# A change to a kernel

A Trainium2 kernel in Tile. Each change is traced through the code before it is run; then its result is given, and at the end why.

## The inputs

From the reference program:

~~~python
kernel_name = 'mk_gnn_ffn_d1_gnn_r8_0ffe34'
~~~

The reference program's inputs, by name, type and shape:

~~~text
x: float32 [6250, 256]
src: int32 [100000]
dst: int32 [100000]
L0_gnn_W: float32 [256, 256]
L0_gnn_att_src: float32 [8, 32]
L0_gnn_att_dst: float32 [8, 32]
L0_gnn_bias: float32 [256]
L0_gnn_ln_scale: float32 [256]
L0_gnn_ln_bias: float32 [256]
L0_ffn_W_gat: float32 [256, 16]
L0_ffn_att_src: float32 [4, 4]
L0_ffn_att_dst: float32 [4, 4]
L0_ffn_b_gat: float32 [16]
L0_ffn_ln_gamma: float32 [16]
L0_ffn_ln_beta: float32 [16]
L0_ffn_W1: float32 [4, 256, 512]
L0_ffn_b1: float32 [4, 512]
L0_ffn_W2: float32 [4, 512, 256]
L0_ffn_b2: float32 [4, 256]
L0_ffn_edge_index: int32 [2, 131072]
~~~

## The kernel

This version passes the check below. Parts that the changes do not touch are left out, as marked.

~~~python
import math
from contextlib import ExitStack
import concourse.bass as bass
import concourse.tile as tile
from concourse import mybir
from concourse._compat import with_exitstack
from concourse.masks import make_identity
F32 = mybir.dt.float32
F16 = mybir.dt.float16
BF = mybir.dt.bfloat16
I32 = mybir.dt.int32
I16 = mybir.dt.int16
AF = mybir.ActivationFunctionType
OP = mybir.AluOpType
AX = mybir.AxisListType
P = 128
N = 6250
NT = 49
D = 256
BIG = 1.0e30
OOB = 1048576.0
EPS = 1e-5
WS = 256.0
TB = 7
HOLD = 44
ZP = 3
KP = 35
KM = 2
KT = 1
BT = 4,12,16,17
NS = 20
YA = 4
XD = 0
XB = 7
YG = 5
SB = 3
NB = 4
NBB = 3
YBB = 5
LE = 3
SF = 16
LP = 6
LB = 0
PST = 1
GP = 7
ZLAG = 2
FAR = 64
S0 = 80
SG = 20
RG = 30
EG = 2, 0
EF = 1, 0
def raw(t, off, ap):
    return bass.AP(tensor=t.tensor, offset=t.offset + off, ap=ap)
def ioff(ap):
    return bass.IndirectOffsetOnAxis(ap=ap, axis=0)
class Phase:
    def __init__(self, name, nch, heads, ch, ends, cut=None, split=False):
# ... lines 59 to 67 left out
        self.split = split
        self.cut = nch if cut is None else cut
        self.groups, self.tiles = [], []
        for lo, hi in ((0, self.cut), (self.cut, nch)):
            c0 = lo
            while c0 < hi:
                n = self.g if hi - c0 > ends[0] * self.g else self.g // 2 if hi - c0 > ends[1] * self.g else self.g // 4
                n = min(n - c0 % n, hi - c0)
                self.groups.append((c0, n))
                c0 += n
            n = ((hi - lo - 1) % 127 + 32) // 32 * 32 - 1 if hi - lo > 127 else hi - lo
            while lo < hi:
                self.tiles.append((lo, min(n, hi - lo)))
                lo += n
                n = 127
        self.q7 = len(self.tiles)
        self.nm = sum(c0 < self.cut for c0, _ in self.tiles)
class K:
    def __init__(self, ctx, tc, a, out):
        self.ctx, self.tc, self.nc, self.a, self.out = ctx, tc, tc.nc, a, out
        self.const = ctx.enter_context(tc.tile_pool(name="const", bufs=1))
        self.dram = ctx.enter_context(tc.tile_pool(name="dram", bufs=1, space=bass.MemoryType.DRAM))
        self.misc = ctx.enter_context(tc.tile_pool(name="misc", bufs=3, space=bass.MemoryType.PSUM))
    def ps(self, name="m"):
        return self.misc.tile([P, 512], F32, tag="misc", name=name)
    def constants(self):
        nc, c = self.nc, self.const
        nc.scalar.preload_act_table_set("natural_log_exp_and_others")
        self.ident = c.tile([P, P], F32, name="ident")
        make_identity(nc, self.ident)
        self.iota = c.tile([P, P], F32, name="iota")
        nc.gpsimd.iota(self.iota, pattern=[[1, P]], base=0, channel_multiplier=0,
                       allow_small_or_imprecise_dtypes=True)
        self.iota_b = c.tile([P, P], BF, name="iota_b")
        nc.vector.tensor_copy(self.iota_b, self.iota)
        self.diff = diff = self.ec.tile([P, P], F32, name="diff")
        nc.gpsimd.iota(diff, pattern=[[1, P]], base=0, channel_multiplier=-1,
                       allow_small_or_imprecise_dtypes=True)
        self.sd = self.ec.tile([P, 2, P], BF, name="sd")
        self.su = self.ec.tile([P, 2, P], F32, name="su")
        for t, i, v in ((self.sd, 0, 1), (self.sd, 1, 1 - P), (self.su, 0, -1), (self.su, 1, P - 1)):
            nc.vector.tensor_scalar(t[:, i, :], diff, float(v), None, op0=OP.is_equal)
        self.node = c.tile([P, 2, NT], F32, name="node")
        nc.gpsimd.iota(self.node, pattern=[[FAR * P, 2], [P, NT]], base=0, channel_multiplier=1,
                       allow_small_or_imprecise_dtypes=True)
        self.iota16 = self.ec.tile([P, SB * P], I16, name="iota16")
        nc.gpsimd.iota(self.iota16, pattern=[[1, SB * P]], base=0, channel_multiplier=0)
        self.crow = self.ec.tile([8, P], F32, name="crows")
        nc.gpsimd.iota(self.crow, pattern=[[P, P]], base=-P, channel_multiplier=P * P,
                       allow_small_or_imprecise_dtypes=True)
        self.plus = c.tile([P, 1], F32, name="plus1")
        nc.vector.memset(self.plus, 1.0)
        self.none = c.tile([P, 1], F32, name="minus1")
        nc.vector.memset(self.none, -1.0)
    def expander(self, ph, tmp):
        nc = self.nc
        w = P * ph.h
        t = tmp.tile([P, P, ph.h], F32, tag="S0", name=f"expf{ph.n}")
        nc.gpsimd.iota(t, pattern=[[1, P], [0, ph.h]], base=0, channel_multiplier=-1,
                       allow_small_or_imprecise_dtypes=True)
        ph.exp = ph.pool.tile([P, w], BF, name=f"exp{ph.n}")
        nc.vector.tensor_scalar(ph.exp, t.rearrange("p a b -> p (a b)"), 0.0, None, op0=OP.is_equal)
    def structure(self, ph, dstf, srcf, tmp):
        nc, c, q = self.nc, self.const, ph.q
        n = ph.n
        if ph.split:
            ph.start = self.starts_matmul(ph, dstf, tmp)
        else:
            ph.start = self.starts_gather(ph, dstf, tmp)
        iota_q = self.iota[:, None, :].to_broadcast([P, q, P])
        iss = tmp.tile([P, q, P], F32, tag="S5", name=f"iss{n}")
        nc.vector.tensor_tensor(iss[:, :, 1:], dstf[:, :, 1:], dstf[:, :, : P - 1], op=OP.not_equal)
        nc.vector.memset(iss[:, :, 0:1], 1.0)
        ph.pen = ph.pool.tile([P, q, P + 1], BF, name=f"pen{n}")
# ... lines 142 to 144 left out
        seg = tmp.tile([P, q, P], F32, tag="S1", name=f"seg{n}")
        for i in range(q):
            nc.vector.tensor_tensor_scan(seg[:, i, :], iss[:, i, :], iss[:, i, :], 0.0, OP.max, OP.max)
        if ph.split:
            ph.segT = ph.pool.tile([P, q * P], BF, name=f"segT{n}")
        ph.srcT = ph.pool.tile([P, q * P], I32, name=f"srcT{n}")
        for src, dst in ((srcf, ph.srcT),) + (((seg, ph.segT),) if ph.split else ()):
            for i0 in range(0, q, 4):
                m = min(4, q - i0)
                pt = self.psr.tile([P, 512], F32, tag="srt", name="trn")
# ... lines 155 to 158 left out
        cols = tmp.tile([P, 3, q], F32, tag="cols", name=f"cols{n}")
# ... lines 160 to 162 left out
        ph.hidx = ph.pool.tile([P, q], I32, name=f"hidx{n}")
        nc.vector.tensor_scalar(ph.hidx, dstf[:, :, 0], float(N - 1), None, op0=OP.min)
        st, pn = ph.start(0)
        ph.ne = c.tile([P, NT], F32, name=f"ne{n}")
        nc.vector.tensor_tensor(ph.ne, pn[:, :NT], st[:, :NT], op=OP.is_gt)
        ph.aidx = c.tile([P, NT], I32, name=f"aidx{n}")
        nc.vector.tensor_tensor(ph.aidx, st[:, :NT], ph.ne, op=OP.mult)
        ph.used = c.tile([P, 1], I32, name=f"used{n}")
        nc.vector.tensor_copy(ph.used, st[:, NT - 1:NT])
        nc.vector.scalar_tensor_tensor(st[:, :NT], ph.ne, -OOB, st[:, :NT], op0=OP.mult, op1=OP.add)
        ph.zidx = ph.pool.tile([P, NT], I32, name=f"zidx{n}")
        nc.vector.tensor_scalar(ph.zidx, st[:, :NT], OOB, None, op0=OP.add)
        if ph.split:
            st, pn = ph.start(1)
            ph.mult = c.tile([P, NT], F32, name=f"mult{n}")
# ... lines 178 to 180 left out
    def squares(self, ph, tmp):
        nc, q, n = self.nc, ph.q, ph.n
        ph.SQ = self.dram.tile([5, q * P * P], BF, name=f"SQ{n}")
        def parts(x, hi, lo, m, tag):
            i = tmp.tile(m, I32, tag=tag[0], name="sqi")
            j = tmp.tile(m, I32, tag=tag[1], name="sqj")
            nc.vector.tensor_tensor(i, x, x, op=OP.mult)
            nc.vector.tensor_single_scalar(j, i, P - 1, op=OP.bitwise_and)
            nc.scalar.copy(lo, j)
            nc.vector.tensor_single_scalar(i, i, 16383 - (P - 1), op=OP.bitwise_and)
            nc.scalar.copy(hi, i)
        rq = [tmp.tile([P, q, P], BF, tag=t, name=f"rq{n}") for t in ("S0", "S2", "S5", "efsrc")]
# ... lines 193 to 197 left out
        row = tmp.tile([1, 5, P], BF, tag="cnt", name=f"sqr{n}")
# ... lines 199 to 201 left out
        rd = self.dram.tile([5, P], BF, name=f"sqd{n}")
        nc.sync.dma_start(rd.rearrange("(o s) e -> o s e", o=1), row)
        ph.sqr = ph.pool.tile([5, P], BF, name=f"sqc{n}")
        nc.sync.dma_start(ph.sqr, rd)
    def starts_matmul(self, ph, dstf, tmp):
        nc, q, n = self.nc, ph.q, ph.n
        hl = tmp.tile([P, q, 2, P], BF, tag="S2", name=f"hl{n}")
        di = tmp.tile([P, q, P], I32, tag="S3", name=f"di{n}")
        d2 = tmp.tile([P, q, P], I32, tag="S4", name=f"dj{n}")
# ... lines 211 to 215 left out
        rd = tmp.tile([P, q, 2, P + 1], BF, tag="S0", name=f"rd{n}")
        nc.vector.memset(rd[:, :, 0, 0:1], 1.0)
        nc.vector.memset(rd[:, :, 1, 0:1], 0.0)
        for i in range(q):
            pr = self.psr.tile([P, 512], F32, tag="srt", name="prev")
# ... lines 221 to 228 left out
    def starts_gather(self, ph, dstf, tmp):
        nc, q, n = self.nc, ph.q, ph.n
        rows = self.dram.tile([q * P, P], F32, name=f"dst{n}")
        nc.sync.dma_start(rows.rearrange("(q p) e -> p q e", p=P), dstf)
        hi = tmp.tile([P, 2, q], I32, tag="c7", name=f"hi{n}")
        hb = tmp.tile([P, 2, q], BF, name=f"hb{n}")
# ... lines 235 to 238 left out
        ol = tmp.tile([P, q, P], BF, tag="S2", name=f"ol{n}")
        oh = tmp.tile([P, q, NT], BF, tag="S4", name=f"oh{n}")
# ... lines 241 to 243 left out
        ph_ = self.pst.tile([P, 512], F32, tag="pst", name="hist")
        for i in range(q):
            nc.tensor.matmul(ph_[:, :NT], lhsT=ol[:, i, :], rhs=oh[:, i, :], start=(i == 0), stop=(i == q - 1))
        hs = tmp.tile([P, 2, NT], F32, tag="none", name=f"hs{n}")
        nc.vector.tensor_copy(hs[:, 0, :], ph_[:, :NT])
        up = tmp.tile([P, 2, P], F32, tag="S0", name=f"up{n}")
        nc.vector.memset(up[:, 0, :], 1.0)
        nc.vector.tensor_scalar(up[:, 1, :], self.diff, 0.0, None, op0=OP.is_gt)
        pc = self.pst.tile([P, 512], F32, tag="pst", name="smaller")
        for j in range(2):
            nc.tensor.matmul(pc[:, j * NT:(j + 1) * NT], lhsT=up[:, j, :], rhs=hs[:, 0, :], start=True, stop=True)
        ct = tmp.tile([P, 2, NT], F32, tag="less", name=f"ct{n}")
# ... lines 256 to 260 left out
        ci = tmp.tile([P, NT], I32, tag="zh", name=f"ci{n}")
        nc.vector.tensor_copy(ci, ct[:, 1, :])
        st = tmp.tile([P, NT + 1], F32, tag="st", name=f"st{n}")
        nc.vector.memset(st[:, NT:], 0.0)
        cnt = tmp.tile([P, NT], F32, tag="cnt", name=f"cnt{n}")
        for k in range(NT):
            r = tmp.tile([P, P], F32, tag="ind", name="crows", bufs=16)
# ... lines 268 to 273 left out
    def successors(self, st):
        nc = self.nc
        pn = self.psr.tile([P, 512], F32, tag="srt", name="next")
        nc.tensor.matmul(pn[:, :NT], lhsT=self.su[:, 0, :], rhs=st[:, :NT], start=True, stop=False)
        nc.tensor.matmul(pn[:, :NT], lhsT=self.su[:, 1, :], rhs=st[:, 1:], start=False, stop=True)
        return pn
    def starts(self, ph, half, rd, dstf, tmp):
        nc, q, n = self.nc, ph.q, f"{ph.n}{half}"
        st = tmp.tile([P, NT + 1], F32, tag="st", name=f"st{n}")
        nc.vector.memset(st[:, NT:], 0.0)
        cnt = tmp.tile([P, NT], F32, tag="cnt", name=f"cnt{n}")
        for k0 in range(0, NT, SB):
            m = min(SB, NT - k0)
            ind = [tmp.tile([P, SB * P], BF, tag="ind", name=f"ind{n}", bufs=16) for _ in range(q)]
# ... lines 288 to 290 left out
            pr = (self.psr.tile([P, 512], F32, tag="srt", name="rows") if k0 // SB % 2 else
                  self.pst.tile([P, 512], F32, tag="pst", name="rows"))
# ... lines 293 to 298 left out
            for j in range(m):
                less = tmp.tile([P, P], F32, tag="less", name="less")
# ... lines 301 to 307 left out
    def chains(self, ph, cols, tmp):
        nc, c, q, n = self.nc, self.const, ph.q, ph.n
        L = q * P
        W = L + 4
        hd = self.dram.tile([3, W], F32, name=f"hd{n}")
        for i in range(3):
            nc.sync.dma_start(raw(hd, i * W + 2, [[1, P], [P, q]]), cols[:, i, :])
        padding = tmp.tile([1, 3, 2], F32, tag="padding", name=f"padding{n}")
# ... lines 316 to 319 left out
        h3 = tmp.tile([q, 3, P], F32, tag="S2", name=f"h3{n}")
        l3 = tmp.tile([q, 3, P], F32, tag="S3", name=f"l3{n}")
        sl = tmp.tile([q, 2, P], F32, tag="S4", name=f"sl{n}")
# ... lines 323 to 334 left out
        crow = tmp.tile([q, P], F32, tag="S5", name=f"crow{n}")
# ... lines 336 to 340 left out
        sd = self.dram.tile([q, 2, P], F32, name=f"sd{n}")
        nc.sync.dma_start(sd, sl)
        srow = [tmp.tile([1, L], F32, tag=f"S{i}", name=f"srow{i}{n}") for i in range(2)]
# ... lines 344 to 347 left out
        LP = ph.tiles[-1][0] + P + 1
        WP = max(LP, L) + 1
        hvd = self.dram.tile([3, WP], F32, name=f"hvd{n}")
# ... lines 351 to 353 left out
        none = tmp.tile([1, 3, WP - L], F32, tag="none", name=f"none{n}")
# ... lines 355 to 359 left out
        c7 = tmp.tile([P, 3, ph.q7], F32, tag="c7", name=f"c7{n}")
        hrow = tmp.tile([P, ph.q7, P], F32, tag="S0", name=f"hrow{n}")
        runs = []
        for i, (c0, _) in enumerate(ph.tiles):
            if runs and c0 == ph.tiles[i - 1][0] + 127:
                runs[-1][1] += 1
            else:
                runs.append([i, 1])
        for lo, m in runs:
            o = ph.tiles[lo][0]
# ... lines 370 to 382 left out
        ph.gidx = ph.pool.tile([P, ph.q7], I32, name=f"gidx{n}")
        ph.sidx = ph.pool.tile([P, ph.q7], I32, name=f"sidx{n}")
        nc.vector.tensor_copy(ph.gidx, c7[:, 1, :])
        nc.vector.tensor_copy(ph.sidx, c7[:, 2, :])
        hvr = tmp.tile([P, ph.q7], F32, tag="hvr", name=f"hvr{n}")
        nc.vector.scalar_tensor_tensor(hvr, c7[:, 0, :], 0.0, c7[:, 0, :], op0=OP.is_ge, op1=OP.add)
        nc.vector.tensor_scalar(hvr, hvr, 1.0, None, op0=OP.subtract)
        ph.L = ph.pool.tile([P, ph.q7, P], F32, name=f"L{n}")
        nc.vector.tensor_tensor(ph.L, hrow, hvr[:, :, None].to_broadcast([P, ph.q7, P]), op=OP.is_equal)
        ph.pc = ph.pool.tile([ph.h, ph.q7, P + 1], BF, name=f"pc{n}")
# ... lines 393 to 398 left out
    def zinit(self, ph, tmp):
        nc = self.nc
        rows = ph.nch * P
        ph.Z = self.dram.tile([rows, ph.h], F32, name=f"Z{ph.n}")
        ph.Zh = self.dram.tile([ph.q * P, ph.h], F32, name=f"Zh{ph.n}")
        ph.P = self.dram.tile([rows, ph.w2], F32, name=f"P{ph.n}")
        tot = rows * ph.h // P
        big = tmp.tile([P, 512], F32, tag="S4", name="bigneg")
# ... lines 407 to 411 left out
    def pinit(self, ph, tmp, anchors):
        nc = self.nc
        zc = tmp.tile([P, 512], F32, name="zeros")
        nc.vector.memset(zc, 0.0)
        tot = (ph.nch - ph.cut) * ph.w2
        zp = ph.P[ph.cut * P:, :].rearrange("(p a) w -> p (a w)", p=P)
        for i, o in enumerate(range(0, tot, 512)):
            m = min(512, tot - o)
            with self.tc.issue_after(anchors[i % len(anchors)][1]):
                nc.scalar.dma_start(zp[:, o:o + m], zc[:, :m])
    def zfill(self, ph, adst, ks, before):
        nc = self.nc
        for k in ks:
            s = nc.gpsimd.indirect_dma_start(
                out=ph.Z[:, :], out_offset=ioff(ph.zidx[:, k:k + 1]), in_=adst[:, k, :],
                in_offset=None, bounds_check=ph.nch * P - 1, oob_is_err=False)
            for o in before:
                self.tc.declare_no_dep(s.ins, o.ins, reason="rows of other nodes")
            before.append(s)
    def zheads(self, ph, adtab, tmp):
        nc = self.nc
        zh = tmp.tile([P, ph.q, ph.h], F32, tag="zh", name=f"zh{ph.n}")
        for i in range(ph.q):
            nc.gpsimd.indirect_dma_start(
                out=zh[:, i, :], out_offset=None, in_=adtab[:, :], in_offset=ioff(ph.hidx[:, i:i + 1]),
                bounds_check=N - 1, oob_is_err=False)
        nc.sync.dma_start(ph.Zh.rearrange("(q p) h -> p q h", p=P), zh)
    def group(self, ph, gi, table, gp, wp):
        nc, H, C, F = self.nc, ph.h, ph.c, ph.f
        c0, n = ph.groups[gi]
        R = n * H
        qi, cc = c0 // P, c0 % P
        hg = ph.g // 2
        ga = [gp.tile([P, hg, ph.w2], F32, tag="ga", name="ga") for _ in range(0, n, hg)]
        parts = [(x, i * hg, min(n - i * hg, hg)) for i, x in enumerate(ga)]
        for i in range(n):
            pool = nc.gpsimd.indirect_dma_start(
                out=ga[i // hg][:, i % hg, :ph.w1], out_offset=None, in_=table[:, :],
                in_offset=ioff(ph.srcT[:, c0 + i:c0 + i + 1]), bounds_check=N - 1, oob_is_err=False)
        zl = wp.tile([P, ph.g, H], F32, tag="zl", name="zl")
        nc.sync.dma_start(zl[1:, :n, :], ph.Z.rearrange("(c e) h -> e c h", e=P)[1:, c0:c0 + n, :])
        nc.sync.dma_start(zl[0:1, :n, :], ph.Zh.rearrange("(o c) h -> o c h", o=1)[:, c0:c0 + n, :])
        asr = wp.tile([P, ph.g, H], F32, tag="asr", name="asr")
# ... lines 455 to 457 left out
        if not ph.split:
            sq = wp.tile([5, ph.g * P], BF, tag="sq", name="sq")
# ... lines 460 to 466 left out
        pe = wp.tile([P, P + 1], F32, tag="pe", name="pe")
        act = nc.scalar.copy(pe[:R], pen)
        t = wp.tile([P, 4, P], F32, tag="t", name="t")
# ... lines 470 to 477 left out
        wm = wp.tile([P, 2, P], F32, tag="wm", name="wm")
# ... lines 479 to 487 left out
    def group_sums(self, ph, state, wp, rp, sub, per_bank, banks=(), first=None):
        nc, H, C, F = self.nc, ph.h, ph.c, ph.f
        c0, n, ga, sq = state
        for s0 in range(0, n, sub):
# ... lines 492 to 497 left out
            if ph.split:
                gb = wp.tile([P, 3, sub, ph.w2], BF, tag="gb", name="gb", bufs=32 // sub)
# ... lines 500 to 504 left out
            M = wp.tile([P, sub, P], BF if ph.split else F32, tag="M", name="M", bufs=32 // sub if ph.split else 2)
# ... lines 506 to 509 left out
            else:
                pd = self.md.tile([P, sub, P], F32, tag="md", name="md")
# ... lines 512 to 515 left out
            ob = wp.tile([P, sub, ph.w2], F32, tag="ob", name="ob", bufs=32 // sub if ph.split else 2)
            for b0 in range(0, m, per_bank):
                mb = min(per_bank, m - b0)
                turn = b0 // per_bank % (2 + len(banks))
                if turn < 2:
                    po = rp.tile([P, 512], F32, tag="po", name="po")
                else:
                    po = banks[turn - 2][0].tile([P, 512], F32, tag=banks[turn - 2][1], name="po")
# ... lines 524 to 532 left out
    def carry_rows(self, ph, q, prev, cp, end=None):
# ... lines 534 to 536 left out
        r0 = cp.tile([P, ph.w2], F32, tag="r0", name="r0")
# ... lines 538 to 545 left out
    def carry(self, ph, q, r0, cp):
# ... lines 547 to 549 left out
        m0 = cp.tile([H, 3, P], F32, tag="m0", name="m0")
# ... lines 551 to 558 left out
        sc = cp.tile([P, 2, H], F32, tag="sc", name="sc")
# ... lines 560 to 563 left out
        g = cp.tile([P, ph.w2], F32, tag="g", name="g")
# ... lines 565 to 567 left out
    def carry_gather(self, ph, q, cp):
        nc = self.nc
        rows = sum(ph.tiles[q]) * P
        ag = cp.tile([P, ph.w2], F32, tag="ag", name="ag")
        nc.gpsimd.indirect_dma_start(
            out=ag, out_offset=None, in_=ph.P[:rows, :], in_offset=ioff(ph.gidx[:, q:q + 1]),
            bounds_check=rows - 1, oob_is_err=False)
        return ag
    def carry_add(self, ph, g, ag, cp):
        nc, H = self.nc, ph.h
        e = cp.tile([P, 3, H], F32, tag="e", name="e")
        nc.vector.tensor_tensor(e[:, 0, :], ag[:, ph.w1:], g[:, ph.w1:], op=OP.max)
        nc.vector.tensor_tensor(e[:, 1, :], ag[:, ph.w1:], e[:, 0, :], op=OP.subtract)
        nc.vector.tensor_tensor(e[:, 2, :], g[:, ph.w1:], e[:, 0, :], op=OP.subtract)
        nc.scalar.activation(e[:, 1:, :], e[:, 1:, :], AF.Exp)
        gs = cp.tile([P, ph.w2], F32, tag="gs", name="gs")
        self.scale_rows(ph, ag, e[:, 1, :])
        self.scale_rows(ph, g, e[:, 2, :], gs)
        nc.vector.tensor_tensor(ag[:, :ph.w1], ag[:, :ph.w1], gs[:, :ph.w1], op=OP.add)
        nc.vector.tensor_copy(ag[:, ph.w1:], e[:, 0, :])
    def carry_put(self, ph, q, ag):
        rows = sum(ph.tiles[q]) * P
        self.nc.gpsimd.indirect_dma_start(
            out=ph.P[:rows, :], out_offset=ioff(ph.sidx[:, q:q + 1]), in_=ag, in_offset=None,
            bounds_check=rows - 1, oob_is_err=False)
    def after(self, instructions):
        st = ExitStack()
        for i in instructions:
            st.enter_context(self.tc.issue_after(i))
        return st
# ... lines 598 to 607 left out
            def rest():
                with self.tc.If(ph.reach > ph.cut * P):
                    list(self.some(ph, table, gp, wp, rp, cp, sub, per_bank,
                                   range(ng, len(ph.groups)), range(nm, ph.q7), []))
# ... lines 612 to 647 left out
    def scale_rows(self, ph, x, s, out=None):
        nc, H, C, F = self.nc, ph.h, ph.c, ph.f
        out = x if out is None else out
        nc.vector.tensor_tensor(out[:, :F].rearrange("p (h c) -> p h c", h=H),
                                x[:, :F].rearrange("p (h c) -> p h c", h=H),
                                s[:, :, None].to_broadcast([P, H, C]), op=OP.mult)
        nc.vector.tensor_tensor(out[:, F:ph.w1], x[:, F:ph.w1], s, op=OP.mult)
    def rstd(self, out, var, tmp, tag, scale=1.0):
        nc = self.nc
        n = var.shape[-1]
        v = tmp.tile([P, 3, n], F32, tag=f"rs{tag}{n}", name="rs", bufs=2)
        x, y, t = (v[:, i, :n] for i in range(3))
        nc.vector.tensor_scalar(x, var, scale, EPS, op0=OP.mult, op1=OP.add)
        nc.scalar.activation(t, x, AF.Ln)
        nc.scalar.activation(y, t, AF.Exp, scale=-0.5)
        nc.vector.tensor_tensor(t, y, y, op=OP.mult)
        nc.vector.scalar_tensor_tensor(t, t, -0.5, x, op0=OP.mult, op1=OP.mult)
        nc.vector.scalar_tensor_tensor(out, t, 1.5, y, op0=OP.add, op1=OP.mult)
    def load_rows(self, eng, tile_, src, k0, m, cols):
        full = m if (k0 + m) * P <= N else m - 1
        if full:
            eng.dma_start(tile_[:, :full, :], src[k0 * P:(k0 + full) * P, :].rearrange("(k p) d -> p k d", p=P))
        if full < m:
            r = N - (k0 + full) * P
            eng.dma_start(tile_[:r, full, :], src[(k0 + full) * P:N, :])
    def store_rows(self, dst, tile_, k0, m, eng=None):
        eng = eng or self.nc.sync
        full = m if (k0 + m) * P <= N else m - 1
        if full:
            eng.dma_start(dst[k0 * P:(k0 + full) * P, :].rearrange("(k p) d -> p k d", p=P), tile_[:, :full, :])
        if full < m:
            r = N - (k0 + full) * P
            eng.dma_start(dst[(k0 + full) * P:N, :], tile_[:r, full, :])
    def phase0(self, ph, p0, rp):
        nc, a, c = self.nc, self.a, self.const
        H = 8
        wc = self.ec.tile([P, 2, D + 2 * H], F32, name="wc")
        nc.scalar.dma_start(wc[:, :, :D], a["L0_gnn_W"].rearrange("(k p) d -> p k d", p=P))
        att = p0.tile([P, 2, D], F32, name="att")
        for i, nm in enumerate(("L0_gnn_att_src", "L0_gnn_att_dst")):
            nc.scalar.dma_start(att[:, i, :], raw(a[nm], 0, [[0, P], [1, D]]))
        wa = p0.tile([P, 2, D], F32, name="wa")
# ... lines 690 to 693 left out
        self.T1 = self.dram.tile([N, D + H], F32, name="T1")
        self.AD1 = self.dram.tile([N, H], F32, name="AD1")
        self.ad1 = self.ec.tile([P, NT, H], F32, name="ad1")
        self.mv = self.ec.tile([P, NT, 2], F32, name="mv")
        self.rs = self.ec.tile([P, NT], F32, name="rs0")
        self.nmr = self.ec.tile([P, NT], F32, name="nmr")
        self.XN = self.dram.tile([NT * P, D], F32, name="XN")
# ... lines 701 to 703 left out
    def phase0_rows(self, b, p0, rp, wc):
        nc, a, H = self.nc, self.a, 8
        k0 = b * TB
        x = p0.tile([P, TB, D], F32, tag="x", name="x", bufs=2)
# ... lines 708 to 710 left out
        st = p0.tile([P, TB, 6], F32, tag="st6", name="st6", bufs=2)
# ... lines 712 to 718 left out
        for i0 in range(0, TB, 2):
            m = min(2, TB - i0)
            pt = self.ps("xT")
            xn = p0.tile([P, 2, D], F32, tag="xn", name="xn", bufs=3)
# ... lines 723 to 731 left out
            xT = p0.tile([P, 4, P], F32, tag="xnT", name="xnT", bufs=3)
            nc.scalar.copy(xT[:, :2 * m].rearrange("p a b -> p (a b)"), pt[:, :2 * m * P])
            for i in range(m):
                k = k0 + i0 + i
                po = rp.tile([P, 512], F32, tag="po", name="po")
# ... lines 737 to 739 left out
                t = p0.tile([P, D + 2 * H], F32, tag="t1", name="t1", bufs=4)
# ... lines 741 to 744 left out
    def bcast(self, name, m, pool=None):
        t = (pool or self.const).tile([P, m], F32, name=f"bc_{name}")
        self.nc.scalar.dma_start(t, raw(self.a[name], 0, [[0, P], [1, m]]))
        return t
    def residuals(self, p, anchors):
        nc, a = self.nc, self.a
        lb = self.bcast("L0_gnn_ln_bias", D, self.ec)
        g = p.tile([1, D], F32, tag="rx", name="gbias")
        gs = p.tile([1, 3, D], BF, tag="ro", name="gparts")
# ... lines 754 to 759 left out
        self.GB = self.dram.tile([3, D], BF, name="GB")
        nc.scalar.dma_start(self.GB.rearrange("(o s) d -> o s d", o=1), gs)
        self.XB = self.dram.tile([NT * P, D], F32, name="XB")
        for k in range(0, NT, 2):
            m = min(2, NT - k)
            with self.tc.issue_after(anchors[2 + k * RG // NT][0]):
                x = p.tile([P, 2, D], F32, tag="rx" if k % 4 else "ro", name="rx")
# ... lines 767 to 769 left out
                nc.vector.tensor_tensor(x[:, :m], x[:, :m], lb[:, None, :].to_broadcast([P, m, D]), op=OP.add)
                nc.sync.dma_start(self.XB[k * P:(k + m) * P, :].rearrange("(k p) d -> p k d", p=P), x[:, :m])
    def gnn_edges(self, ph, tmp):
        nc, a = self.nc, self.a
        out = []
        E = a["dst"].shape[0]
        full = E // P
        fq = full // P
        for nm, pad in (("dst", 8191), ("src", 0)):
            ti = tmp.tile([P, ph.q, P], I32, tag="S3" if nm == "dst" else "S1", name=f"ei{nm}")
# ... lines 780 to 787 left out
            tf = tmp.tile([P, ph.q, P], F32, tag=f"ef{nm}", name=f"ef{nm}")
            if nm == "src":
                nc.vector.tensor_scalar(tf, ti, float(N - 1), None, op0=OP.min)
            else:
                nc.vector.tensor_scalar(tf, ti, 8191.0, None, op0=OP.min)
            out.append(tf)
        return out
    def sort_edges(self, ph, tmp, sp, out, anchors):
        nc, a = self.nc, self.a
        ei = a["L0_ffn_edge_index"]
        T = 1024
        pi = sp.tile([P, 1], I32, name="pi")
        nc.gpsimd.iota(pi, pattern=[[0, 1]], base=0, channel_multiplier=1)
        bit = sp.tile([P, 8], I32, name="bit")
# ... lines 802 to 805 left out
        sgn = sp.tile([P, 9], F32, name="sgn")
        nc.vector.tensor_scalar(sgn[:, :8], bit, -2.0, 1.0, op0=OP.mult, op1=OP.add)
        chg = sp.tile([P, 8], F32, name="chg")
        nc.vector.tensor_copy(chg[:, 0:1], sgn[:, 0:1])
        nc.vector.tensor_tensor(chg[:, 1:8], sgn[:, 1:8], sgn[:, 0:7], op=OP.mult)
        def buf(nm):
            return sp.tile([P, T], F32, tag="key", name=nm, bufs=2)
        steps = [0]
        def step(x, j, flip=False):
            steps[0] += 1
            if steps[0] <= S0:
                with self.tc.issue_after(self.early):
                    return step_(x, j, flip)
            with self.tc.issue_after(anchors[1 + (steps[0] - S0) * SG // (153 - S0)][0]):
                return step_(x, j, flip)
        def step_(x, j, flip):
            y = buf("y")
            xv = x.rearrange("p (n w d) -> p n w d", w=2, d=j)
            yv = y.rearrange("p (n w d) -> p n w d", w=2, d=j)
            lo, hi, oh = xv[:, :, 0, :], xv[:, :, 1, :], yv[:, :, 1, :]
            if flip:
                hi, oh = hi[:, :, ::-1], oh[:, :, ::-1]
            nc.vector.tensor_tensor(yv[:, :, 0, :], lo, hi, op=OP.min)
            nc.vector.tensor_tensor(oh, lo, hi, op=OP.max)
            return y
        x = buf("x0")
        e2 = ei.rearrange("s (p t) -> s p t", p=P)
        for t in range(0, T, 512):
            k = x[:, t:t + 512].bitcast(I32)
            si = sp.tile([P, 512], I32, tag="rx", name="si")
            di = sp.tile([P, 512], I32, tag="ro", name="dii")
# ... lines 837 to 854 left out
        for s in range(1, 8):
            y = buf("ys")
            nc.vector.tensor_scalar(y, x, chg[:, s:s + 1], None, op0=OP.mult)
            x = self.flip_pt(y, buf, sp)
# ... lines 859 to 867 left out
        kd = self.dram.tile([P, T], F32, name="keys")
        nc.sync.dma_start(kd, x)
        kt = tmp.tile([P, ph.q, P], F32, tag="S0", name="kt")
        nc.sync.dma_start(kt, kd.rearrange("a t -> (a t)").rearrange("(q p e) -> p q e", p=P, e=P))
        ki = kt.bitcast(I32)
        kj = tmp.tile([P, ph.q, P], I32, tag="S1", name="kj")
        nc.vector.tensor_single_scalar(kj, ki, 13, op=OP.logical_shift_right)
        nc.vector.tensor_single_scalar(kj, kj, 16383, op=OP.bitwise_and)
        tf = tmp.tile([P, ph.q, P], F32, tag="efdst", name="sdst")
        nc.vector.tensor_copy(tf, kj)
        out.append(tf)
        kj2 = tmp.tile([P, ph.q, P], I32, tag="S2", name="kj2")
        nc.vector.tensor_single_scalar(kj2, ki, 8191, op=OP.bitwise_and)
        tf = tmp.tile([P, ph.q, P], F32, tag="efsrc", name="ssrc")
        nc.vector.tensor_copy(tf, kj2)
        out.append(tf)
    def flip_pt(self, x, buf, sp):
        nc = self.nc
        y = buf("yt")
        for h in range(2):
            pt = self.psr.tile([P, 512], F32, tag="srt", name="srt")
            for b in range(4):
                o = (h * 4 + b) * P
                nc.tensor.transpose(pt[:, b * P:(b + 1) * P], x[:, o:o + P], self.ident)
            nc.scalar.copy(y[:, h * 512:(h + 1) * 512], pt)
        return y
    def weights(self, wp, anchors):
        nc, a, c = self.nc, self.a, self.const
        self.wd = self.dram.tile([8, P, 2, 1024], F16, name="wd")
        self.b1 = c.tile([P, 4, 4], F32, name="b1")
        nc.scalar.dma_start(self.b1, a["L0_ffn_b1"].rearrange("e (f p) -> p e f", p=P))
        for e in range(4):
            for i, src, w in ((e, a["L0_ffn_W1"][e].rearrange("(k p) f -> p k f", p=P), 512),
                              (e + 4, a["L0_ffn_W2"][e].rearrange("(f p) d -> p f d", p=P), 256)):
                for h in range(2):
                    with self.tc.issue_after(anchors[8 + 3 * i + h][1]):
                        s = wp.tile([P, 512], F32, tag="wst", name="wst")
                        m = 512 // w
                        nc.scalar.dma_start(s.rearrange("p (k f) -> p k f", f=w), src[:, h * m:(h + 1) * m])
                        hl = wp.tile([P, 2, 512], F16, tag="whl", name="whl")
                        self.split(hl[:, 0], hl[:, 1], s)
                        nc.sync.dma_start(self.wd[i][:, :, h * 512:(h + 1) * 512], hl)
        H = 4
        wg = self.wg = c.tile([P, 2, 24], F32, name="wg")
        nc.scalar.dma_start(wg[:, :, :16], a["L0_ffn_W_gat"].rearrange("(k p) d -> p k d", p=P))
        t = wp.tile([P, 2, 16], F32, name="wgt")
        at = wp.tile([P, 2, 16], F32, name="wga")
# ... lines 915 to 920 left out
    def split(self, hi, lo, x):
        nc = self.nc
        nc.scalar.mul(hi, x, WS)
        nc.vector.scalar_tensor_tensor(lo, x, WS, hi, op0=OP.mult, op1=OP.subtract)
    def nodes1(self, ph, nx, np_, rp, pf, tp):
        nc, c = self.nc, self.const
        sc = self.bcast("L0_gnn_ln_scale", D, np_)
        self.Y = self.dram.tile([5, NT * P, D], F32, name="Y")
        self.xf = [self.slot([P, 2, 4, P], F32, "xf") for _ in range(-(-NT // 4))]
        self.w1, self.w2 = [], []
        for e in range(4):
            self.w1.append(self.slot([P, 2, 2, 512], F16, "w1", e == 3))
            self.w2.append(self.slot([P, 2, 4, 256], F16, "w2", e == 3))
        self.T2 = self.dram.tile([N, 20], F32, name="T2")
        self.AD2 = self.dram.tile([N, 4], F32, name="AD2")
        self.t2 = c.tile([P, NT, 24], F32, name="t2")
        one = np_.tile([3, P], BF, name="one")
        nc.vector.memset(one, 1.0)
        gb = np_.tile([3, D], BF, name="gb")
        nc.scalar.dma_start(gb, self.GB)
        before, done = [], []
        for b, k0 in enumerate(range(0, NT, NB)):
            nb = min(NB, NT - k0)
            A = np_.tile([P, NB, ph.w1], F32, tag="A", name="A", bufs=NBB)[:, :nb, :]
            for i in range(nb):
                self.gather_a(ph, A[:, i, :], k0 + i)
            done.append(range(k0, k0 + nb))
            rc = np_.tile([P, NB, 8], F32, tag="rc", name="rc", bufs=4)[:, :nb]
            nc.vector.tensor_scalar(rc, A[:, :, D:D + 8], 1e-16, None, op0=OP.add)
            nc.vector.reciprocal(rc, rc)
            nc.vector.tensor_tensor(rc, rc, ph.ne[:, k0:k0 + nb, None].to_broadcast([P, nb, 8]), op=OP.mult)
            ys = np_.tile([P, NB, D], F32, tag="ys", name="ys", bufs=YBB)[:, :nb, :]
            sm = np_.tile([P, NB], F32, tag="s0", name="sums", bufs=4)[:, :nb]
            for i in range(nb):
                k = k0 + i
                xb = np_.tile([P, D], F32, tag="xb", name="xb", bufs=3)
                nc.sync.dma_start(xb, self.XN[k * P:(k + 1) * P, :])
                z = A[:, i, :D]
                eng = nc.gpsimd if k >= NB * NBB and k % ZP == 1 else nc.vector
                eng.tensor_tensor(z.rearrange("p (h c) -> p h c", h=8), z.rearrange("p (h c) -> p h c", h=8),
                                        rc[:, i, :, None].to_broadcast([P, 8, 32]), op=OP.mult)
                pz = (rp.tile([P, 512], F32, tag="po", name="pz") if i % 2 else
                      pf.tile([P, 512], F32, tag=("pm", "py")[i // 2 % 2], name="pz"))
# ... lines 964 to 966 left out
                q = np_.tile([P, D], F32, tag="q", name="q", bufs=3)
                nc.scalar.activation(q, pz[:, :D], AF.Exp, bias=self.none)
                nc.vector.scalar_tensor_tensor(ys[:, i, :], q, 1.0, pz[:, :D], op0=OP.min, op1=OP.max,
                                               accum_out=sm[:, i:i + 1])
            nm, var, scale = self.moments(ys, sm, np_)
            if k0 == HOLD // NB * NB:
                for w in self.w1 + self.w2:
                    nc.vector.tensor_copy(w[:, 0, 0, 0:1], ys[:, 0, 0:1])
            rs = np_.tile([P, NB], F32, tag="nrs", name="nrs", bufs=4)[:, :nb]
            self.rstd(rs, var, np_, "1", scale)
            for i in range(nb):
                k = k0 + i
                y = ys[:, i, :]
                xb = np_.tile([P, D], F32, tag="xb2", name="xb2", bufs=4)
                nc.sync.dma_start(xb, self.XB[k * P:(k + 1) * P, :])
                nc.vector.scalar_tensor_tensor(y, y, nm[:, i:i + 1], sc, op0=OP.add, op1=OP.mult)
                nc.vector.scalar_tensor_tensor(y, y, rs[:, i:i + 1], xb, op0=OP.mult, op1=OP.add)
                nc.sync.dma_start(self.Y[4, k * P:(k + 1) * P, :], y)
            mean, var, _ = self.moments(ys, None, np_)
            rs2 = np_.tile([P, 2, NB], F32, tag="nrs2", name="nrs2", bufs=4)[:, :, :nb]
            self.rstd(rs2[:, 0], var, np_, "2")
            nc.vector.scalar_tensor_tensor(rs2[:, 1], mean, -1.0, rs2[:, 0], op0=OP.mult, op1=OP.mult)
            for i in range(nb):
                k = k0 + i
                xn = np_.tile([P, D], F32, tag="xn2", name="xn2", bufs=3)
                if k % 4 < XD:
                    nc.vector.tensor_scalar(xn, ys[:, i, :], rs2[:, 0, i:i + 1], rs2[:, 1, i:i + 1],
                                            op0=OP.mult, op1=OP.add)
                else:
                    nc.scalar.activation(xn, ys[:, i, :], AF.Identity, bias=rs2[:, 1, i:i + 1],
                                         scale=rs2[:, 0, i:i + 1])
                pt = self.ps("x2T")
# ... lines 999 to 1002 left out
                if i == 0:
                    pg = tp.tile([P, NB, 24], F32, tag="tp", name="t2p")
# ... lines 1005 to 1011 left out
    def moments(self, x, sums, np_):
        nc, m = self.nc, x.shape[1]
        if sums is not None:
            w = np_.tile([P, 2, NB], F32, tag="mw", name="mw", bufs=4)[:, :, :m]
            nc.vector.tensor_scalar(w[:, 0], sums, -1.0 / D, None, op0=OP.mult)
            for i in range(m):
                j = np_.tile([P, D], F32, tag="sq", name="sq", bufs=1)
                nc.scalar.activation(j, x[:, i, :], AF.Square, bias=w[:, 0, i:i + 1], accum_out=w[:, 1, i:i + 1])
            return w[:, 0], w[:, 1], 1.0 / D
        mv = np_.tile([P, NB, 2], F32, tag="mv", name="mv", bufs=8)[:, :m]
        st = np_.tile([P, NB, 6], F32, tag="st6", name="nst", bufs=8)[:, :m]
# ... lines 1023 to 1026 left out
    def slot(self, shape, dtype, name, last=False):
        return self.lx.tile(shape, dtype, tag="last" if last else "slot", name=name, bufs=2 if last else NS)
    def gather_a(self, ph, A, k):
        return self.nc.gpsimd.indirect_dma_start(
            out=A, out_offset=None, in_=ph.P[:, :], in_offset=ioff(ph.aidx[:, k:k + 1]),
            bounds_check=ph.nch * P - 1, oob_is_err=False)
    def experts(self, fp, pf):
        nc = self.nc
        for e in range(4):
            for w, i in ((self.w1[e], e), (self.w2[e], e + 4)):
                nc.scalar.dma_start(w.rearrange("p s k f -> p s (k f)"), self.wd[i])
        b2 = fp.tile([P, 4, D], F32, name="b2")
        nc.scalar.dma_start(b2, raw(self.a["L0_ffn_b2"], 0, [[0, P], [D, 4], [1, D]]))
        self.xs = []
        for e in range(4):
            for b in range(-(-NT // 4)):
                nt = min(4, NT - b * 4)
                if e == 0:
                    x = self.slot([P, 2, 2, 512], F16, "xs")
                    xv = x.rearrange("p s j (k t) -> p s j k t", t=P)
                    nc.scalar.copy(xv[:, 0, :, :nt], self.xf[b][:, :, :nt])
                    nc.vector.tensor_tensor(xv[:, 1, :, :nt], self.xf[b][:, :, :nt], xv[:, 0, :, :nt], op=OP.subtract)
                    self.xs.append(x)
                T = nt * P
                t0 = b * 512
                hh = fp.tile([P, 4, 512], F16, tag="hh", name="hh", bufs=2)
                hl = fp.tile([P, 4, 512], F16, tag="hl", name="hl", bufs=2)
                for f in range(4):
                    pm = pf.tile([P, 512], F32, tag="pm", name="pm")
                    n = 0
                    for ww, xx in ((0, 0), (1, 0), (0, 1)):
                        for j in range(2):
                            nc.tensor.matmul(pm[:, :T], lhsT=self.w1[e][:, ww, j, f * P:(f + 1) * P],
                                             rhs=self.xs[b][:, xx, j, :T], start=(n == 0), stop=(n == 5))
                            n += 1
                    ge = fp.tile([P, 512], F32, tag="ge", name="ge", bufs=3)
                    gelu = nc.scalar.activation(ge[:, :T], pm[:, :T], AF.Gelu, bias=self.b1[:, e, f:f + 1],
                                                scale=1.0 / WS)
                    nc.vector.tensor_copy(hh[:, f, :T], ge[:, :T])
                    nc.vector.tensor_tensor(hl[:, f, :T], ge[:, :T], hh[:, f, :T], op=OP.subtract)
                self.gelu = gelu.ins
                yb = fp.tile([P, 4, D], F32, tag="yb", name="yb", bufs=2)
                for t in range(0, nt, 2):
                    m = min(2, nt - t)
                    py = pf.tile([P, 512], F32, tag="py", name="py")
                    for u in range(m):
                        n = 0
                        for f in range(4):
                            for xx, ww in ((hh, 0), (hh, 1), (hl, 0)):
                                nc.tensor.matmul(py[:, u * D:(u + 1) * D], lhsT=xx[:, f, (t + u) * P:(t + u + 1) * P],
                                                 rhs=self.w2[e][:, ww, f, :], start=(n == 0), stop=(n == 11))
                                n += 1
                    nc.vector.scalar_tensor_tensor(
                        yb[:, t:t + m, :], py[:, :m * D].rearrange("p (a d) -> p a d", a=m), 1.0 / WS,
                        b2[:, e:e + 1, :].to_broadcast([P, m, D]), op0=OP.mult, op1=OP.add)
                nc.sync.dma_start(self.Y[e, t0:t0 + T, :].rearrange("(k p) d -> p k d", p=P), yb[:, :nt, :])
    def loops(self, ph, np_):
        nc = self.nc
        V = nc.vector
        far = np_.tile([P, 20], F32, name="far")
# ... lines 1087 to 1089 left out
        e = np_.tile([P, 2, NT, 4], F32, name="le")
        q = np_.tile([P, NT, 4], F32, name="lq")
# ... lines 1092 to 1101 left out
        w = np_.tile([P, NT // 2 + 1, 16], F32, name="lw")
# ... lines 1103 to 1109 left out
    def nodes2_begin(self, ffn, np_, anchors):
        nc, a = self.nc, self.a
        bg = self.bcast("L0_ffn_b_gat", 16)
        lg = self.bcast("L0_ffn_ln_gamma", 16)
        lb = self.bcast("L0_ffn_ln_beta", 16)
        ear = np_.tile([P, 4, 4], F32, name="ear")
        nc.gpsimd.iota(ear, pattern=[[1, 4], [-1, 4]], base=0, channel_multiplier=0,
                       allow_small_or_imprecise_dtypes=True)
        nc.vector.tensor_scalar(ear, ear, 0.5, None, op0=OP.is_gt)
        V = nc.vector
        lh = np_.tile([P, 4], F32, name="lh")
        V.tensor_reduce(lh, lb.rearrange("p (h e) -> p e h", h=4), axis=AX.X, op=OP.add)
        top = np_.tile([P, NT], F32, name="top")
        V.tensor_scalar(top, ffn.ne, 0.5, 2.0 * BIG, op0=OP.subtract, op1=OP.mult)
        self.g2 = bg, lg, lh, ear, top
        self.ys = [self.load_y(k) for k in range(NS + 2 + YA)]
    def load_y(self, k):
        i = k % (NS + 2 + YA)
        if i < YA:
            y = self.ya.tile([P, 4, D], F32, tag="y", name="ya", bufs=YA)
        else:
            y = self.slot([P, 4, D], F32, "y", i >= NS + YA)
        self.nc.sync.dma_start(y, self.Y[:4, k * P:(k + 1) * P, :].rearrange("e p d -> p e d"))
        return y
    def nodes2(self, ph, np_, anchors):
        nc = self.nc
        with self.after((self.gelu, anchors[-1][1])):
            nc.scalar.preload_act_table_set("natural_log_exp_and_others")
        As, batches = [], []
        for nb in BT:
            batches.append((sum(m for _, m in batches), nb))
        for k0, nb in batches:
            A = np_.tile([P, nb, ph.w2], F32, name=f"A2{k0}")
            for i in range(nb):
                nc.gpsimd.indirect_dma_start(
                    out=A[:, i, :], out_offset=None, in_=ph.P[:, :], in_offset=ioff(ph.aidx[:, k0 + i:k0 + i + 1]),
                    bounds_check=ph.nch * P - 1, oob_is_err=False)
            As.append(A)
        gates = []
        for i, (k0, nb) in enumerate(batches):
            gates.append(self.gates(k0, nb, As[i], ph, np_))
            if i:
                self.combine(*batches[i - 1], gates[i - 1], np_)
        self.combine(*batches[-1], gates[-1], np_)
    def gates(self, k0, nb, A, ph, np_):
        nc = self.nc
        V = nc.vector
        bg, lg, lb, ear, top = self.g2
        def tl(shape, nm, bufs=1):
            n = math.prod(shape)
            t = np_.tile([P, n // nb * max(BT)], F32, tag=nm, name=nm, bufs=bufs)[:, :n]
            names = "abc"[:len(shape)]
            return t.rearrange(f"p ({' '.join(names)}) -> p {' '.join(names)}", **dict(zip(names, shape)))
# ... lines 1163 to 1170 left out
        M = tl([nb, 4], "gM")
        V.tensor_tensor(M, m, s, op=OP.max)
# ... lines 1173 to 1222 left out
    def combine(self, k0, nb, gw, np_):
        nc = self.nc
        V = nc.vector
        for i in range(nb):
            k = k0 + i
            r = min(P, N - k * P)
            x1 = np_.tile([P, D], F32, tag="x1", name="x1", bufs=XB)
            nc.sync.dma_start(x1, self.Y[4, k * P:(k + 1) * P, :])
            y = self.ys[k]
            late = k >= KP
            three = not late and k % KM < KT
            n = 3 if three else 2
            dg = np_.tile([P, 3, P], F32, tag="dg", name="dg", bufs=3)
            pb = self.ps("gb2")[:, :D]
            if not late:
                nc.tensor.matmul(pb, lhsT=self.ident, rhs=x1, start=True, stop=False)
            for u in range(n):
                nc.scalar.mul(dg[:, u, :], self.ident, gw[:, i, 1 + u:2 + u])
                nc.tensor.matmul(pb, lhsT=dg[:, u, :], rhs=y[:, 1 + u, :], start=(u == 0 and late), stop=(u == n - 1))
            o = np_.tile([P, D], F32, tag="o", name="o", bufs=3)
            V.scalar_tensor_tensor(o, y[:, 0, :], gw[:, i, 0:1], pb, op0=OP.mult, op1=OP.add)
            if late:
                nc.scalar.mul(y[:, 3, :], y[:, 3, :], gw[:, i, 3:4])
                nc.gpsimd.tensor_tensor(x1, x1, y[:, 3, :], op=OP.add)
                V.tensor_tensor(o, o, x1, op=OP.add)
            elif not three:
                V.scalar_tensor_tensor(o, y[:, 3, :], gw[:, i, 3:4], o, op0=OP.mult, op1=OP.add)
            nc.sync.dma_start(self.out[k * P:k * P + r, :], o[:r])
            if k + NS + 2 + YA < NT:
                self.ys.append(self.load_y(k + NS + 2 + YA))
@with_exitstack
def kernel_body(ctx, tc, args, out):
    nc = tc.nc
    k = K(ctx, tc, args, out)
    gnn = Phase("g", -(-args["dst"].shape[0] // P), 8, 32, EG)
    ffn = Phase("f", args["L0_ffn_edge_index"].shape[1] // P, 4, 4, EF, cut=603, split=True)
    early = ExitStack()
    k.ec = early.enter_context(tc.tile_pool(name="ec", bufs=1))
    gnn.pool, ffn.pool = k.ec, k.const
    k.constants()
    tmp = early.enter_context(tc.tile_pool(name="tmp", bufs=1))
    k.pst = early.enter_context(tc.tile_pool(name="pst", bufs=PST, space=bass.MemoryType.PSUM))
    k.md = early.enter_context(tc.tile_pool(name="md", bufs=1, space=bass.MemoryType.PSUM))
    k.psr = early.enter_context(tc.tile_pool(name="psr", bufs=1, space=bass.MemoryType.PSUM))
    k.rp = rp = early.enter_context(tc.tile_pool(name="rp", bufs=2, space=bass.MemoryType.PSUM))
    dstf, srcf = k.gnn_edges(gnn, tmp)
    cols = k.structure(gnn, dstf, srcf, tmp)
    with tc.tile_pool(name="p0", bufs=1) as p0:
# ... lines 1271 to 1279 left out
    gp = early.enter_context(tc.tile_pool(name="gp", bufs=GP))
    wp = early.enter_context(tc.tile_pool(name="wp", bufs=2))
    cp = early.enter_context(tc.tile_pool(name="cp", bufs=1))
    sp = early.enter_context(tc.tile_pool(name="sp", bufs=1))
# ... lines 1284 to 1293 left out
    tmp2 = ctx.enter_context(tc.tile_pool(name="tmp2", bufs=1))
    gp2 = ctx.enter_context(tc.tile_pool(name="gp2", bufs=6))
    wp2 = ctx.enter_context(tc.tile_pool(name="wp2", bufs=2))
    rp2 = ctx.enter_context(tc.tile_pool(name="rp2", bufs=2, space=bass.MemoryType.PSUM))
    pf = ctx.enter_context(tc.tile_pool(name="pf", bufs=1, space=bass.MemoryType.PSUM))
    cp2 = ctx.enter_context(tc.tile_pool(name="cp2", bufs=2))
    k.lx = ctx.enter_context(tc.tile_pool(name="lx", bufs=1))
    if True:
        with tc.tile_pool(name="n1", bufs=1) as n1, \
                tc.tile_pool(name="tp", bufs=1, space=bass.MemoryType.PSUM) as tp:
# ... lines 1304 to 1308 left out
        k.lag = 1
        anchors = k.edges(ffn, k.T2, gp2, wp2, rp2, cp2, SF, SF)
        k.pinit(ffn, tmp2, anchors)
        with k.after(anchors[LP]):
            k.loops(ffn, tmp2)
        k.ya = ctx.enter_context(tc.tile_pool(name="ya", bufs=1))
        with tc.tile_pool(name="fp", bufs=1) as fp:
            k.experts(fp, pf)
    n2 = ctx.enter_context(tc.tile_pool(name="n2", bufs=1))
    k.nodes2_begin(ffn, n2, anchors)
    k.rest()
    k.nodes2(ffn, n2, anchors)
_INS = ['x', 'src', 'dst', 'L0_gnn_W', 'L0_gnn_att_src', 'L0_gnn_att_dst', 'L0_gnn_bias', 'L0_gnn_ln_scale',
        'L0_gnn_ln_bias', 'L0_ffn_W_gat', 'L0_ffn_att_src', 'L0_ffn_att_dst', 'L0_ffn_b_gat', 'L0_ffn_ln_gamma',
        'L0_ffn_ln_beta', 'L0_ffn_W1', 'L0_ffn_b1', 'L0_ffn_W2', 'L0_ffn_b2', 'L0_ffn_edge_index']
_OUTS = [((6250, 256), 'float32')]
def kernel(**inputs):
# ... lines 1326 to 1332 left out
    for name in _INS:
        a = _np.ascontiguousarray(inputs[name])
        arrays[f"in_{name}_dram"] = a
        args[name] = nc.dram_tensor(f"in_{name}_dram", a.shape, _mybir.dt.from_np(a.dtype), kind="ExternalInput").ap()
    outs = []
    for i, (shape, dtype) in enumerate(_OUTS):
        dt = _mybir.dt.from_np(_np.dtype(dtype))
        outs.append(nc.dram_tensor(f"out_{i}_dram", shape, dt, kind="ExternalOutput").ap())
# ... lines 1341 to 1345 left out
~~~

## The check

Each version is built for the chip and then run in the instruction-level simulator with its race detector on. The run must end, and the outputs must be finite and agree with the reference within bounds. A version can fail by a data race, a semaphore race, a deadlock, NaN or inf, wrong values, a read of memory that it has not written, or a refusal by the build. The simulator fills memory that was never written with NaN and refuses most reads of bytes that still belong to an earlier tile. Tile gives a tile its slot at its first write; tiles of one tag take their slots in the order in which the code first writes them, while other ready work may be reordered; a deadlock over slots is found when the kernel is built.

## Change 1, to the kernel above

~~~diff
--- before.py
+++ after.py
@@ -24,14 +24,14 @@
 TB = 7
 HOLD = 44
 ZP = 3
-KP = 35
+KP = 42
 KM = 2
 KT = 1
-BT = 4,12,16,17
+BT = 3,8,12,13,13
 NS = 20
 YA = 4
+YX = 4
 XD = 0
-XB = 7
 YG = 5
 SB = 3
 NB = 4
@@ -1122,13 +1122,14 @@
         top = np_.tile([P, NT], F32, name="top")
         V.tensor_scalar(top, ffn.ne, 0.5, 2.0 * BIG, op0=OP.subtract, op1=OP.mult)
         self.g2 = bg, lg, lh, ear, top
-        self.ys = [self.load_y(k) for k in range(NS + 2 + YA)]
+        self.ys = [self.load_y(k) for k in range(self.ny)]
     def load_y(self, k):
-        i = k % (NS + 2 + YA)
-        if i < YA:
-            y = self.ya.tile([P, 4, D], F32, tag="y", name="ya", bufs=YA)
-        else:
-            y = self.slot([P, 4, D], F32, "y", i >= NS + YA)
+        i = k % self.ny
+        for n, pool, tag in self.yslots:
+            if i < n:
+                break
+            i -= n
+        y = pool.tile([P, 4, D], F32, tag=tag, name="y", bufs=n)
         self.nc.sync.dma_start(y, self.Y[:4, k * P:(k + 1) * P, :].rearrange("e p d -> p e d"))
         return y
     def nodes2(self, ph, np_, anchors):
@@ -1226,7 +1227,7 @@
         for i in range(nb):
             k = k0 + i
             r = min(P, N - k * P)
-            x1 = np_.tile([P, D], F32, tag="x1", name="x1", bufs=XB)
+            x1 = self.xp.tile([P, D], F32, tag="ga", name="x1")
             nc.sync.dma_start(x1, self.Y[4, k * P:(k + 1) * P, :])
             y = self.ys[k]
             late = k >= KP
@@ -1248,8 +1249,8 @@
             elif not three:
                 V.scalar_tensor_tensor(o, y[:, 3, :], gw[:, i, 3:4], o, op0=OP.mult, op1=OP.add)
             nc.sync.dma_start(self.out[k * P:k * P + r, :], o[:r])
-            if k + NS + 2 + YA < NT:
-                self.ys.append(self.load_y(k + NS + 2 + YA))
+            if k + self.ny < NT:
+                self.ys.append(self.load_y(k + self.ny))
 @with_exitstack
 def kernel_body(ctx, tc, args, out):
     nc = tc.nc
@@ -1315,6 +1316,10 @@
         with tc.tile_pool(name="fp", bufs=1) as fp:
             k.experts(fp, pf)
     n2 = ctx.enter_context(tc.tile_pool(name="n2", bufs=1))
+    yx = ctx.enter_context(tc.tile_pool(name="yx", bufs=1))
+    k.yslots = (YA, k.ya, "y"), (NS, k.lx, "slot"), (2, k.lx, "last"), (2, wp2, "M"), (YX, yx, "y")
+    k.ny = sum(n for n, _, _ in k.yslots)
+    k.xp = gp2
     k.nodes2_begin(ffn, n2, anchors)
     k.rest()
     k.nodes2(ffn, n2, anchors)
~~~

### Trace

1. The diff, hunk by hunk.
 - Constants: `KP` 35 to 42, `BT` to `3,8,12,13,13`, new `YX = 4`, `XB` removed.
 - `nodes2_begin`: the number of early loads becomes `self.ny`.
 - `load_y`: walks `self.yslots` for a pool, tag and `bufs`; the tile is still `[P, 4, D]` F32.
 - `combine`: `x1` moves from `np_` tag `"x1"` to `self.xp` tag `"ga"`.
 - `combine` tail: the reload distance becomes `self.ny`.
 - `kernel_body`: new pool `yx`; `yslots` over `k.ya`, `k.lx` (two tags), `wp2` tag `"M"` and `yx`; `k.ny`; `k.xp = gp2`.

2. Batch constants. 3+8+12+13+13 = 49 = `NT`, so batches start at 0, 3, 11, 23, 36 and cover tiles 0..48. In `gates`, `tl` makes `[P, n // nb * max(BT)]` and slices `[:, :n]`. `max(BT)` is now 13, and the largest nb is 13, so the slice fits. `A2{k0}` names stay distinct. This closes at `n // nb * max(BT)`.

3. `KP = 42`. For k = 40, `late` is false, `k % 2 < 1` makes `three` true, and three matmuls run after the identity matmul, which has `start=True`. For k = 41, `three` is false: n = 2, then the `elif not three` line adds `y[:, 3, :]`. For k = 42, `late` is true: the first diagonal matmul starts with `u == 0 and late`, and x1 is added on `nc.gpsimd` from SBUF operands. Every tile sums four experts and x1 exactly once. No GpSimd operand is in PSUM. This closes at the `start=` expressions.

4. The walk in `load_y`. `ny` = 4 + 20 + 2 + 2 + 4 = 32.
 - k = 0: i = 0 < 4, `k.ya`.
 - k = 4..23: `slot`, bufs 20 = `NS`.
 - k = 24, 25: `last`, bufs 2, matching `slot(..., last)`.
 - k = 26, 27: i = 26-4-20-2 = 0 and 1, so `wp2`, tag `"M"`, bufs 2.
 - k = 28..31: `yx`, bufs 4.
 - k = 32: i = 0, back to `k.ya`, reusing the slot of tile 0.
 The reload runs for k + 32 < 49, so k = 0..16 append tiles 32..48 and `self.ys` reaches 49 entries. The last one is appended at k = 16, before `y = self.ys[k]` needs index 32. Indices are sound.

5. Names before use. `k.yslots`, `k.ny` and `k.xp` are set before `k.nodes2_begin(ffn, n2, anchors)`. `XB` was used only in the line that the diff replaces. `wp2` and `gp2` were entered on `ctx`, so both are still open. No fault.

6. Shape of the borrowed `M` slots. `group_sums` makes `M = wp.tile([P, sub, P], BF if ph.split else F32, tag="M", ... bufs=32 // sub if ph.split else 2)`. For `ffn`, `split=True` and the sub passed to `k.edges` is `SF` = 16. A slot is 16 * 128 * 2 = 4096 bytes per partition, and there are 32 // 16 = 2 slots. A y tile is 4 * 256 * 4 = 4096 bytes and asks for bufs=2. Size and count agree, so no growth comes from this tag.

7. The life of those two slots. Question: does anything write tag `"M"` of `wp2` after y tiles 26 and 27 take it? The order in `kernel_body` is `k.nodes2_begin(...)`, `k.rest()`, `k.nodes2(...)`. The printed part of `rest` reads `with self.tc.If(ph.reach > ph.cut * P): list(self.some(ph, table, gp, wp, rp, cp, sub, per_bank, range(ng, len(ph.groups)), ...))`. Its `wp` comes from the enclosing call; the ffn call is `k.edges(ffn, k.T2, gp2, wp2, rp2, cp2, SF, SF)`, the only printed call with `ffn`. The body of `some` is left out, but it receives `wp`, `sub` and `per_bank`, which are the arguments of `group_sums`, and it is handed group indices. So `rest` makes `M` tiles in `wp2`, after the two y tiles in code order.

8. Whether the rest has any groups. `cut=603`. `sort_edges` views `[P, 1024]` keys as `(q p e)` with p = e = 128, so 131072 = q * 16384 and q = 8; the count of 128-edge chunks (the line for q is left out) is then past 7 * 128 = 896 if q is its rounded-up eighth-of-1024 measure. `pinit` also initialises `(ph.nch - ph.cut) * ph.w2` columns, so chunks above 603 exist. The groups from `ng` on are non-empty. The condition is a runtime one, so the instructions and their slot requests exist at build whether or not the branch is taken.

9. Who releases y tiles 26 and 27. Their writers are the `dma_start` of `load_y`, in `nodes2_begin`. Their readers are `combine` for k = 26 and k = 27: the matmuls with `rhs=y[:, 1 + u, :]`, `V.scalar_tensor_tensor(o, y[:, 0, :], gw[:, i, 0:1], pb, ...)` and, for k = 27, `V.scalar_tensor_tensor(o, y[:, 3, :], gw[:, i, 3:4], o, ...)`. Tile 26 is in batch (23, 13). Both slots are held until these have run.

10. What `combine(26)` waits for. It needs `gw` from `gates(23, 13, As[3], ...)`, which needs `As[3]`, gathered by `indirect_dma_start(out=A[:, i, :], ..., in_=ph.P[:, :], ...)`. That read covers all of `ph.P`. The rest's carry rows are scattered by `carry_put` into `ph.P[:rows, :]`, and it runs `range(nm, ph.q7)`. The gather therefore follows the If block as a read after write.

11. The cycle. The first `M` of the rest needs one of two slots. Both belong to y 26 and y 27, since tiles of one tag are first written in code order and the loads come first. Those slots are freed by `combine(26)` and `combine(27)`; these wait for the gather from `ph.P`; the gather waits for the rest; the rest waits for its `M`. Could the scheduler put the rest first? Only by giving a later tile of the tag its slot earlier, which the stated order excludes. The earlier `slot`, `last` and `y` tags are not printed as used by the rest, so they do not close such a loop.

12. `x1` on tag `"ga"` of `gp2`. These tiles are made in `combine`, after the rest's `ga` tiles, so the rest needs nothing from them. The slot is at least 1 KiB if `hg * w2 * 4` is: `T2` rows are 20 wide and `w2` is at least that, with hg the half group. In any case a tag takes the largest tile. At most six x1 are in flight, and each is read by its own tile's work. No second cycle.

13. Space. `yx` adds 16384 bytes per partition; seven x1 slots give back 7168, and gate tiles shrink by 4/17. The total cannot be formed because of omitted tiles in `gates`. A refusal for space remains possible but is not shown.

14. Ranking. Arithmetic, indices and operands hold. The borrowed `wp2` `"M"` slots form a wait cycle through `k.rest()` on every schedule, which the build should find as a slot deadlock. Lack of space is a lesser possibility. The forecast is a deadlock.

Verdict before the run: it deadlocks (chance of passing: 7 in 100).

### Result

The version deadlocked.

~~~text
DeadlockException: Deadlock detected!
Tile M_26036 (needed by I-25863, BassTileConditionalBlock from kernel.py::609) is waiting for a slot of tag 'M' (without tag= or offset=, a tile's tag is its name) of pool 'wp2' (bufs=2); all of that tag's slots are held by y_25851, y_25853.
Tile y_29592 (needed by I-29593, InstDMACopy from kernel.py::1133) is waiting for a slot of tag 'y' (without tag= or offset=, a tile's tag is its name) of pool 'ya' (bufs=4); all of that tag's slots are held by y_25799, y_25801, y_25803, y_25805.
Tile y_29711 (needed by I-29712, InstDMACopy from kernel.py::1133) is waiting for a slot of tag 'slot' of pool 'lx' (bufs=20); all of that tag's slots are held by y_25807, y_25809, y_25811, y_25813, y_25815, y_25817, y_25819, y_25821, y_25823, y_25825, y_25827, y_25829, y_25831, y_25833, y_25835, y_25837, y_25839, y_25841, y_25843, y_25845.
If the tiles on a line above must be live at the same time, raise bufs= for their tag or give some of them another tag.
  line 1346, in kernel: with _tile.TileContext(nc, schedule_with_timeline_sim=True) as tc:
~~~

## Trying a fix

Step 11 found this fault: `M_26036`, wanted by the conditional block at line 609, waits on `wp2` with bufs=2, held by `y_25851` and `y_25853`, y tiles 26 and 27. A repair must write those two only after `k.rest()`.

~~~diff
--- before.py
+++ after.py
@@ -1123,5 +1123,5 @@
         V.tensor_scalar(top, ffn.ne, 0.5, 2.0 * BIG, op0=OP.subtract, op1=OP.mult)
         self.g2 = bg, lg, lh, ear, top
-        self.ys = [self.load_y(k) for k in range(self.ny)]
+        self.ys = [self.load_y(k) for k in range(self.ny - 2)]
     def load_y(self, k):
         i = k % self.ny
@@ -1318,9 +1318,10 @@
     n2 = ctx.enter_context(tc.tile_pool(name="n2", bufs=1))
     yx = ctx.enter_context(tc.tile_pool(name="yx", bufs=1))
-    k.yslots = (YA, k.ya, "y"), (NS, k.lx, "slot"), (2, k.lx, "last"), (2, wp2, "M"), (YX, yx, "y")
+    k.yslots = (YA, k.ya, "y"), (NS, k.lx, "slot"), (2, k.lx, "last"), (YX, yx, "y"), (2, wp2, "M")
     k.ny = sum(n for n, _, _ in k.yslots)
     k.xp = gp2
     k.nodes2_begin(ffn, n2, anchors)
     k.rest()
+    k.ys += [k.load_y(i) for i in range(k.ny - 2, k.ny)]
     k.nodes2(ffn, n2, anchors)
 _INS = ['x', 'src', 'dst', 'L0_gnn_W', 'L0_gnn_att_src', 'L0_gnn_att_dst', 'L0_gnn_bias', 'L0_gnn_ln_scale',
~~~

With `M` last in `yslots`, tiles 30 and 31 take its slots, and their loads follow `k.rest()` in the code, so every `M` of the rest comes first. Tiles 0 to 29 load early from pools the rest does not visibly use, and `self.ys` holds 32 entries before `combine` appends tile 32. The `ya` and `slot` waits in the message are reloads behind the cycle. No byte is added. Chance of passing: 85 in 100.

The patched version passed the check.

The run confirms that taking the two `"M"` slots after `k.rest()` removes the cycle, and that `yx` fits; it was not run on a chip. The patch cures the fault. Only y tiles 30 and 31 lose their place before the rest, and with it a possible overlap of their loads with that block; `KP`, `BT`, all 32 slots and the `x1` move stay. The reordering of `yslots` was not tested alone. The word "must" before the patch is too strict: giving the two borrowed tiles slots that the rest does not need would also break this cycle.

## Why change 1 failed

The rule is the stated one: tiles of one tag are first written in the order in which the code writes them, so a borrower written first keeps its slot until its last reader has run. If that reader waits for later work that needs a slot of the same tag, and no other slot of the tag can come free first, no order of the remaining work helps. Before change 1, y tiles came only from `k.ya` and `k.lx`, so none held a slot of `wp2`.

On a chip. The build stops while the instructions are being ordered, so no program exists and nothing reaches a chip.

The trace in hindsight. Step 11 decided it, on the ground of steps 6, 7, 9 and 10, which hold. Recounted: `ny` 32, reloads for k = 0 to 16, batch sum 49, slot size 4096 bytes in both uses, `yx` 16384 bytes against 7168 given back. Steps 7 and 10 leaned on the left-out body of `some`, and step 8 on the left-out line for `q`; the message settles that the block does need `M`. The space doubt of step 13 is answered by the patched version, which keeps `yx` and passes. The `x1` move of step 12 stays in it too.

To carry over. When a tile borrows another tag's slots, find every later request for that tag, including those inside a conditional block, and check that the borrower's last reader does not depend on that later work, unless the tag keeps enough other slots for it.
